# A change to a kernel

A Trainium2 kernel in raw Bass. Each change is traced through the code before it is run; then its result is given, and at the end why.

## The inputs

The reference program's inputs, by name, type and shape:

~~~text
r_dense: float32 [2048, 13]
r_sparse: int32 [2048, 26]
L0_rec_tables: float32 [26, 1250, 32]
L0_rec_lin_sparse_w: float32 [26, 1250]
L0_rec_lin_dense_w: float32 [13]
L0_rec_conv1_w: float32 [128, 676]
L0_rec_conv1_b: float32 [128]
L0_rec_conv2_w: float32 [128, 1664]
L0_rec_conv2_b: float32 [128]
L0_rec_cin_w: float32 [128, 1]
L0_rec_cin_b: float32 [1]
L0_rec_W1: float32 [845, 1024]
L0_rec_b1: float32 [1024]
L0_rec_W2: float32 [1024, 512]
L0_rec_b2: float32 [512]
L0_rec_W3: float32 [512, 256]
L0_rec_b3: float32 [256]
L0_rec_deep_w: float32 [256, 1]
L0_rec_deep_b: float32 [1]
L0_rec_bias: float32 [1]
~~~

## The kernel

This version passes the check below.

~~~python
from contextlib import ExitStack
import numpy as np
import concourse.bass as bass
from concourse import mybir
F32 = mybir.dt.float32
BF16 = mybir.dt.bfloat16
I32 = mybir.dt.int32
ALU = mybir.AluOpType
ACT = mybir.ActivationFunctionType
AX_X = mybir.AxisListType.X
P = 128
B, M, V, D, ND = 2048, 26, 1250, 32, 13
ROW = D + 1
TILES = B // P
STEP_D = 8
STEPS = D // STEP_D
COLS = STEP_D * P
CHUNK = 512
H = 64
PARTS = 3
PM = PARTS * M
PAIRS = M // 2
K1 = 3
F1N, F2N, F3N = 1024, 512, 256
KD = 7
DEEP_ROWS = M * ROW + ND
LAST_E = M * ROW - (KD - 1) * P
LAST_K = LAST_E + ND
GROUPS = B // CHUNK
HP_SLOTS = 4
UNITS = [0, 1, 2, 3, 4, "A", 5, ("K", 0), 6, ("K", 1), 7, ("K", 2), 8, 9, 10, 11, 12]
UNITS_LAST = list(range(PAIRS))
N_UNITS = len(UNITS)
N_PRODUCTS = PAIRS + K1
POS_A = UNITS.index("A")
PROLOGUE_UNITS = 1 + K1
def pair_rows():
    rows = [(k, p) for k in range(K1) for p in range(P)]
    free = {h: [r for r in rows if r[1] % M == h] for h in range(M)}
    second = {}
    for h in range(M):
        for gap in range(M // 2 + 1):
            m = (h + gap) % M
            if gap == M // 2 and h > m:
                continue
            own, other = (h, m) if free[h] else (m, h)
            second[free[own].pop(0)] = other
    assert len(second) == M * (M + 1) // 2
    return second
def is_product(unit):
    return unit != "A"
def products_before(units, pos):
    return sum(is_product(u) for u in units[:pos])
def build(nc, table, sparse, dense_t, lin_dense, pair_a, pair_b, w2rows, conv1_b, conv2_b, cin_w,
          scalars, W1, b1, W2, b2, W3, b3, deep_w, sel_first, sel_second, sel_pair, ident_b, ident_f,
          out):
    with ExitStack() as ctx:
        def sb(name, shape, dt=F32):
            return ctx.enter_context(nc.sbuf_tensor(name, shape, dt))
        def pb(name, shape, dt=F32):
            return ctx.enter_context(nc.psum_tensor(name, shape, dt))
        def sem(name):
            return ctx.enter_context(nc.semaphore(name))
        raw_idx = sb("raw_idx", [P, TILES, M], I32)
        field_base = sb("field_base", [P, TILES, M], I32)
        wrapped = sb("wrapped", [P, TILES, M])
        idx_all = sb("idx_all", [P, TILES, M], I32)
        idx_stage = sb("idx_stage", [P, M], I32)
        idb = sb("idb", [P, P], BF16)
        idf = sb("idf", [P, P])
        selA = sb("selA", [PM, P], BF16)
        selK = sb("selK", [PM, K1, P], BF16)
        selJ = sb("selJ", [PM, PAIRS, P], BF16)
        w1a = sb("w1a", [P, K1, P])
        w1b = sb("w1b", [P, K1, P])
        w1s = sb("w1s", [P, K1, P])
        w2s = sb("w2s", [P, PAIRS, H])
        bias1 = sb("bias1", [P, 1])
        bias2 = sb("bias2", [P, 1])
        wd1 = sb("wd1", [P, KD, F1N])
        wd2 = sb("wd2", [P, F1N // P, F2N])
        wd3 = sb("wd3", [P, F2N // P, F3N])
        bd1 = sb("bd1", [P, F1N // P])
        bd2 = sb("bd2", [P, F2N // P])
        bd3 = sb("bd3", [P, F3N // P])
        wdo = sb("wdo", [P, F3N // P])
        cw1 = sb("cw1", [H + ND, 1])
        cw2 = sb("cw2", [P, 1])
        sc3 = sb("sc3", [P, 3])
        bias_out = sb("bias_out", [P, 1])
        emb = sb("emb", [P, M, ROW])
        rem = sb("rem", [P, M, D])
        parts = sb("parts", [P, D, PM], BF16)
        deep_t = sb("deep_t", [P, KD, B])
        x0t = [sb(f"x0t{i}", [PM, COLS], BF16) for i in range(2)]
        first_both = sb("first_both", [P, 2, COLS])
        first = [first_both[:, i, :] for i in range(2)]
        xk_both = sb("xk_both", [P, 2, COLS])
        xk = [xk_both[:, i, :] for i in range(2)]
        r1_both = sb("r1_both", [P, 2, COLS])
        r1 = [r1_both[0:H, i, :] for i in range(2)]
        r2 = [sb(f"r2_{i}", [P, CHUNK]) for i in range(2)]
        hp_all = sb("hp_all", [P, HP_SLOTS, COLS])
        hp = [hp_all[:, i, :] for i in range(HP_SLOTS)]
        sum1 = sb("sum1", [H + ND, B])
        sum2 = sb("sum2", [P, B])
        tmp1 = sb("tmp1", [H, P])
        tmp2 = sb("tmp2", [P, P])
        lin_sum = sb("lin_sum", [P, TILES])
        h1 = hp_all[:, :, :].rearrange("p s (a n) -> p (s a) n", n=CHUNK)
        h2 = xk_both[:, :, :].rearrange("p s (a n) -> p (s a) n", n=CHUNK)
        h3 = [both[:, :, :].rearrange("p s n -> p (s n)") for both in (first_both, r1_both)]
        orow = r2[0][:, :]
        bc = [pb(f"bc{i}", [P, COLS]) for i in range(2)]
        xn = pb("xn", [P, COLS])
        y2 = pb("y2", [P, CHUNK])
        tr = pb("tr", [P, CHUNK])
        tr_b = tr[:, :].bitcast(BF16)
        idx_loaded = sem("idx_loaded")
        sel_loaded = sem("sel_loaded")
        w1_loaded = sem("w1_loaded")
        w2_loaded = sem("w2_loaded")
        deep_loaded = sem("deep_loaded")
        end_loaded = sem("end_loaded")
        iota_done = sem("iota_done")
        idx_step = sem("idx_step")
        w1_summed = sem("w1_summed")
        bias_summed = sem("bias_summed")
        idx_staged = sem("idx_staged")
        pool_held = sem("pool_held")
        gathered = sem("gathered")
        split = sem("split")
        lin_done = sem("lin_done")
        x0t_turned = sem("x0t_turned")
        x0t_copied = sem("x0t_copied")
        deep_turned = sem("deep_turned")
        deep_copied = sem("deep_copied")
        spread = sem("spread")
        first_copied = sem("first_copied")
        multiplied = sem("multiplied")
        contracted = sem("contracted")
        xn_read = sem("xn_read")
        y2_read = sem("y2_read")
        r1_reduced = sem("r1_reduced")
        r1_added = sem("r1_added")
        r2_reduced = sem("r2_reduced")
        r2_added = sem("r2_added")
        acc_ready = sem("acc_ready")
        act_done = sem("act_done")
        out_ready = sem("out_ready")
        row_ready = sem("row_ready")
        stored = sem("stored")
        def spread_by(s, pos):
            return s * N_UNITS + (PROLOGUE_UNITS + pos + 1)
        def product_by(s, pos, units=UNITS):
            return s * N_PRODUCTS + (K1 + products_before(units, pos + 1))
        def products_through(s):
            return s * N_PRODUCTS + K1
        SPLITS = 4
        GATHERED = 16 * M
        def over_tiles(eng, tile):
            tile(0, True, False)
            with eng.Fori(1, TILES - 1) as t:
                tile(t, False, False)
            tile(TILES - 1, False, True)
        block = ctx.enter_context(nc.Block())
        @block.sync
        def _(sp):
            sp.dma_start(raw_idx[:, :, :], sparse.rearrange("(t p) m -> p t m", p=P)).then_inc(idx_loaded, 16)
            for dst, src in ((idb[:, :], ident_b), (selA[:, :], sel_first),
                             (selK[:, :, :], sel_second), (selJ[:, :, :], sel_pair)):
                sp.dma_start(dst, src).then_inc(sel_loaded, 16)
            for dst, src in ((w1a[:, :, :], pair_a), (w1b[:, :, :], pair_b),
                             (bias1[:, :], conv1_b.rearrange("(p o) -> p o", o=1))):
                sp.dma_start(dst, src).then_inc(w1_loaded, 16)
            sp.dma_start(w2s[:, :, :], w2rows).then_inc(w2_loaded, 16)
            for c in range(2):
                sp.dma_start(bias2[H * c:H * c + H, :], conv2_b[H:2 * H].rearrange("(p o) -> p o", o=1)).then_inc(w2_loaded, 16)
            for dst, src in ((idf[:, :], ident_f),
                             (deep_t[LAST_E:LAST_K, KD - 1, :], dense_t),
                             (wd1[:, 0:KD - 1, :], W1[0:(KD - 1) * P, :].rearrange("(k p) n -> p k n", p=P)),
                             (wd1[0:LAST_K, KD - 1, :], W1[(KD - 1) * P:DEEP_ROWS, :]),
                             (wd2[:, :, :], W2.rearrange("(k p) n -> p k n", p=P)),
                             (wd3[:, :, :], W3.rearrange("(k p) n -> p k n", p=P)),
                             (bd1[:, :], b1),
                             (bd2[:, :], b2),
                             (bd3[:, :], b3)):
                sp.dma_start(dst, src).then_inc(deep_loaded, 16)
            for dst, src in ((wdo[:, :], deep_w),
                             (cw1[0:H, :], cin_w[0:H, :]), (cw2[0:H, :], cin_w[H:2 * H, :]),
                             (cw2[H:P, :], cin_w[H:2 * H, :]),
                             (cw1[H:H + ND, :], lin_dense.rearrange("(p o) -> p o", o=1)),
                             (sum1[H:H + ND, :], dense_t), (sc3[:, :], scalars)):
                sp.dma_start(dst, src).then_inc(end_loaded, 16)
            sp.wait_ge(row_ready, GROUPS)
            sp.dma_start(out.rearrange("(g n) -> g n", n=CHUNK),
                         orow[0:32 * (GROUPS - 1) + 1:32, :]).then_inc(stored, 16)
            sp.wait_ge(stored, 16)
        SEL_LOADED, W1_LOADED, W2_LOADED, DEEP_LOADED, END_LOADED = 64, 48, 48, 144, 112
        @block.gpsimd
        def _(pool):
            nc.gpsimd.iota(field_base[:, :, :], [[0, TILES], [V, M]], base=0, channel_multiplier=0).then_inc(iota_done, 1)
            def hold():
                pool.sem_inc(pool_held, 1)
            def gather(t):
                hold()
                nc.gpsimd.tensor_copy(idx_stage[:, :], idx_all[:, bass.ds(t, 1), :].rearrange("p a m -> p (a m)")).then_inc(idx_staged, 1)
                pool.wait_ge(idx_staged, t + 1)
                hold()
                for m in range(M):
                    nc.gpsimd.indirect_dma_start(
                        out=emb[:, m, :], out_offset=None, in_=table,
                        in_offset=bass.IndirectOffsetOnAxis(ap=idx_stage[:, m:m + 1], axis=0)).then_inc(gathered, 16)
            def split_parts(t):
                def part(i):
                    return parts[:, :, i * M:(i + 1) * M].rearrange("p d m -> p m d")
                pool.wait_ge(gathered, t * GATHERED + GATHERED)
                hold()
                nc.gpsimd.tensor_copy(part(0), emb[:, :, 0:D]).then_inc(split, 1)
                pool.wait_ge(split, t * SPLITS + 1)
                nc.gpsimd.tensor_tensor(rem[:, :, :], emb[:, :, 0:D], part(0), ALU.subtract).then_inc(split, 1)
                pool.wait_ge(split, t * SPLITS + 2)
                hold()
                nc.gpsimd.tensor_copy(part(1), rem[:, :, :]).then_inc(split, 1)
                pool.wait_ge(split, t * SPLITS + 3)
                nc.gpsimd.tensor_tensor(part(2), rem[:, :, :], part(1), ALU.subtract).then_inc(split, 1)
            pool.wait_ge(idx_step, 4)
            gather(0)
            split_parts(0)
            def next_tile(t):
                pool.wait_ge(split, t * SPLITS + SPLITS)
                pool.wait_ge(deep_turned, t * 2 + 2)
                pool.wait_ge(lin_done, t + 1)
                gather(t + 1)
                pool.wait_ge(x0t_turned, t * STEPS + STEPS)
                split_parts(t + 1)
            with pool.Fori(0, TILES - 1) as t:
                next_tile(t)
        @block.vector
        def _(dve):
            dve.wait_ge(idx_loaded, 16)
            nc.vector.tensor_scalar(wrapped[:, :, :], raw_idx[:, :, :], 0.0, float(V), ALU.is_lt, ALU.mult).then_inc(idx_step, 1)
            dve.wait_ge(idx_step, 1)
            nc.vector.tensor_tensor(wrapped[:, :, :], wrapped[:, :, :], raw_idx[:, :, :], ALU.add).then_inc(idx_step, 1)
            dve.wait_ge(idx_step, 2)
            nc.vector.tensor_scalar(wrapped[:, :, :], wrapped[:, :, :], 0.0, float(V - 1), ALU.max, ALU.min).then_inc(idx_step, 1)
            dve.wait_ge(idx_step, 3)
            dve.wait_ge(iota_done, 1)
            nc.vector.tensor_tensor(idx_all[:, :, :], wrapped[:, :, :], field_base[:, :, :], ALU.add).then_inc(idx_step, 1)
            dve.wait_ge(w1_loaded, W1_LOADED)
            nc.vector.tensor_tensor(w1s[:, :, :], w1a[:, :, :], w1b[:, :, :], ALU.add).then_inc(w1_summed, 1)
            dve.wait_ge(end_loaded, END_LOADED)
            nc.vector.tensor_reduce(bias_out[:, :], sc3[:, :], AX_X, ALU.add).then_inc(bias_summed, 1)
            def product(number, slot, ready, other):
                n, local = number
                dve.wait_ge(spread, ready)
                if local >= HP_SLOTS or not isinstance(n, int):
                    dve.wait_ge(contracted, n - HP_SLOTS + 1)
                nc.vector.tensor_tensor(hp[local % HP_SLOTS][:, :], bc[slot][:, :], other, ALU.mult).then_inc(multiplied, 1)
            dve.wait_ge(first_copied, 1)
            for k in range(K1):
                product((k, k), (1 + k) % 2, 2 + k, first[0][:, :])
            def reduce_r1(t, sl):
                s = t * STEPS + sl
                dve.wait_ge(xn_read, s + 1)
                if sl > 0:
                    if sl > 1 or not isinstance(t, int) or t > 0:
                        dve.wait_ge(r1_added, t * (STEPS - 1) + (sl - 1))
                    dst = tmp1[:, :]
                else:
                    dst = sum1[0:H, bass.ds(t * P, P)]
                nc.vector.tensor_reduce(dst, r1[sl % 2][:, :].rearrange("p (q b) -> p b q", b=P), AX_X, ALU.add).then_inc(r1_reduced, 1)
            def add_r1(t, sl):
                dve.wait_ge(r1_reduced, t * STEPS + (sl + 1))
                acc = sum1[0:H, bass.ds(t * P, P)]
                nc.vector.tensor_tensor(acc, acc, tmp1[:, :], ALU.add).then_inc(r1_added, 1)
            def reduce_r2(t, sl):
                s = t * STEPS + sl
                dve.wait_ge(y2_read, s + 1)
                if sl > 0:
                    if sl > 1 or not isinstance(t, int) or t > 0:
                        dve.wait_ge(r2_added, t * (STEPS - 1) + (sl - 1))
                    dst = tmp2[:, :]
                else:
                    dst = sum2[:, bass.ds(t * P, P)]
                nc.vector.tensor_reduce(dst, r2[sl % 2][:, :].rearrange("p (q b) -> p b q", b=P), AX_X, ALU.add).then_inc(r2_reduced, 1)
            def add_r2(t, sl):
                dve.wait_ge(r2_reduced, t * STEPS + (sl + 1))
                acc = sum2[:, bass.ds(t * P, P)]
                nc.vector.tensor_tensor(acc, acc, tmp2[:, :], ALU.add).then_inc(r2_added, 1)
            def tile(t, is_first, is_last):
                for sl in range(STEPS):
                    s = t * STEPS + sl
                    units = UNITS_LAST if is_last and sl == STEPS - 1 else UNITS
                    before = (t, sl - 1) if sl else (t - 1, STEPS - 1)
                    has_before = not (is_first and sl == 0)
                    dve.wait_ge(xn_read, s + 1)
                    for pos, unit in enumerate(units):
                        if unit == "A":
                            continue
                        if unit == ("K", 0):
                            dve.wait_ge(first_copied, s + 2)
                        other = xk[sl % 2] if isinstance(unit, int) else first[(sl + 1) % 2]
                        local = K1 + products_before(units, pos)
                        product((s * N_PRODUCTS + local, local + (0 if is_first and sl == 0 else HP_SLOTS)),
                                (sl + pos) % 2, spread_by(s, pos), other[:, :])
                        if pos == 1:
                            reduce_r1(t, sl)
                        if pos == 3 and sl:
                            add_r1(t, sl)
                        if pos == 6 and has_before:
                            reduce_r2(*before)
                        if pos == 8 and has_before and before[1]:
                            add_r2(*before)
                        if pos == 9 and sl == 0:
                            dve.wait_ge(gathered, t * GATHERED + GATHERED)
                            nc.vector.tensor_reduce(lin_sum[:, bass.ds(t, 1)], emb[:, :, D], AX_X, ALU.add).then_inc(lin_done, 1)
            over_tiles(dve, tile)
            reduce_r2(TILES - 1, STEPS - 1)
            add_r2(TILES - 1, STEPS - 1)
        N_ACC = (F1N + F2N + F3N) // P
        LAST_PRODUCT = product_by(TILES * STEPS - 1, PAIRS - 1, UNITS_LAST)
        @block.tensor
        def _(pe):
            def turn_x0(t, sl):
                for q in range(STEP_D):
                    last = nc.tensor.transpose(tr_b[0:PM, q * P:(q + 1) * P], parts[:, sl * STEP_D + q, :], idb[:, :])
                last.then_inc(x0t_turned, 1)
            def turn_deep(ks):
                numbers = emb[:, :, :].rearrange("p m e -> p (m e)")
                for i, k in enumerate(ks):
                    n = min(P, M * ROW - k * P)
                    last = nc.tensor.transpose(tr[0:n, i * P:(i + 1) * P], numbers[:, k * P:k * P + n], idf[:, :])
                last.then_inc(deep_turned, 1)
            def broadcast(unit, slot, sl):
                x = x0t[sl % 2] if isinstance(unit, int) else x0t[(sl + 1) % 2]
                sel = selJ[:, unit, :] if isinstance(unit, int) else selA[:, :] if unit == "A" else selK[:, unit[1], :]
                for c in range(2):
                    last = nc.tensor.matmul(bc[slot][:, c * CHUNK:(c + 1) * CHUNK], sel, x[:, c * CHUNK:(c + 1) * CHUNK],
                                            start=True, stop=True)
                last.then_inc(spread, 1)
            def contract(unit, slot):
                for c in range(2):
                    src = hp[slot][:, c * CHUNK:(c + 1) * CHUNK]
                    if isinstance(unit, int):
                        last = nc.tensor.matmul(y2[H * c:H * c + H, :], w2s[:, unit, :], src,
                                                start=(unit == 0), stop=(unit == PAIRS - 1))
                    else:
                        last = nc.tensor.matmul(xn[:, c * CHUNK:(c + 1) * CHUNK], w1s[:, unit[1], :], src,
                                                start=(unit[1] == 0), stop=(unit[1] == K1 - 1))
                last.then_inc(contracted, 1)
            pe.wait_ge(sel_loaded, SEL_LOADED)
            pe.wait_ge(split, SPLITS)
            turn_x0(0, 0)
            pe.wait_ge(x0t_copied, 1)
            broadcast("A", 0, -1)
            broadcast(("K", 0), 1, -1)
            pe.wait_ge(first_copied, 1)
            broadcast(("K", 1), 0, -1)
            pe.wait_ge(w1_summed, 1)
            for k in range(K1):
                pe.wait_ge(multiplied, k + 1)
                if k == 0:
                    broadcast(("K", 2), 1, -1)
                contract(("K", k), k % HP_SLOTS)
            pe.wait_ge(w2_loaded, W2_LOADED)
            pe.wait_ge(deep_loaded, DEEP_LOADED)
            def tile(t, is_first, is_last):
                def contract_unit(units, s, pos):
                    unit = units[pos]
                    if not is_product(unit):
                        return
                    pe.wait_ge(multiplied, product_by(s, pos, units))
                    if unit == 0 and not (isinstance(s, int) and s == 0):
                        pe.wait_ge(y2_read, s)
                    if unit == ("K", 0):
                        pe.wait_ge(xn_read, s + 1)
                    contract(unit, (K1 + products_before(units, pos)) % HP_SLOTS)
                for sl in range(STEPS):
                    s = t * STEPS + sl
                    final = is_last and sl == STEPS - 1
                    units = UNITS_LAST if final else UNITS
                    for pos, unit in enumerate(units):
                        if pos >= 2 and units[pos - 2] == "A":
                            pe.wait_ge(first_copied, s + 2)
                        elif pos >= 2:
                            pe.wait_ge(multiplied, product_by(s, pos - 2, units))
                        else:
                            pe.wait_ge(multiplied, products_through(s) + (pos - 1))
                        if pos == 0:
                            pe.wait_ge(x0t_copied, s + 1)
                        if unit == "A":
                            pe.wait_ge(x0t_copied, s + 2)
                        broadcast(unit, (sl + pos) % 2, sl)
                        if pos == 2 and not final:
                            if sl == STEPS - 1:
                                pe.wait_ge(split, t * SPLITS + 2 * SPLITS)
                                turn_x0(t + 1, 0)
                            else:
                                if sl == 1:
                                    pe.wait_ge(deep_copied, t * 2 + 2)
                                turn_x0(t, sl + 1)
                        if sl == 0 and pos == 6:
                            pe.wait_ge(gathered, t * GATHERED + GATHERED)
                            pe.wait_ge(x0t_copied, s + 2)
                            turn_deep(range(4))
                        if sl == 0 and pos == 10:
                            pe.wait_ge(deep_copied, t * 2 + 1)
                            turn_deep(range(4, KD))
                        if pos >= 2:
                            contract_unit(units, s, pos - 2)
                        elif not (is_first and sl == 0):
                            contract_unit(UNITS, s - 1, N_UNITS - 2 + pos)
                if is_last:
                    for pos in range(PAIRS - 2, PAIRS):
                        contract_unit(UNITS_LAST, TILES * STEPS - 1, pos)
            over_tiles(pe, tile)
            def deep_group(g, is_first):
                cols = bass.ds(g * CHUNK, CHUNK)
                base = g * N_ACC
                def layer(at, tiles, weights, rows, rhs, inputs):
                    for m in range(tiles):
                        a = at + m
                        if not (is_first and a < 2):
                            pe.wait_ge(act_done, base + (a - 1))
                        for k in range(rows):
                            if m == 0 and inputs is not None:
                                pe.wait_ge(act_done, base + (inputs + k + 1))
                            kp = LAST_K if inputs is None and k == rows - 1 else P
                            last = nc.tensor.matmul(bc[a % 2][:, 0:CHUNK], weights[0:kp, k, m * P:(m + 1) * P],
                                                    rhs(k, kp), start=(k == 0), stop=(k == rows - 1))
                        last.then_inc(acc_ready, 1)
                layer(0, F1N // P, wd1, KD, lambda k, kp: deep_t[0:kp, k, cols], None)
                layer(F1N // P, F2N // P, wd2, F1N // P, lambda k, kp: h1[:, k, :], 0)
                layer((F1N + F2N) // P, F3N // P, wd3, F2N // P, lambda k, kp: h2[:, k, :], F1N // P)
            pe.wait_ge(multiplied, LAST_PRODUCT)
            pe.wait_ge(deep_copied, 2 * TILES)
            deep_group(0, True)
            with pe.Fori(1, GROUPS) as g:
                deep_group(g, False)
            pe.wait_ge(end_loaded, END_LOADED)
            pe.wait_ge(xn_read, TILES * STEPS)
            pe.wait_ge(r1_reduced, TILES * STEPS)
            pe.wait_ge(r1_added, TILES * (STEPS - 1))
            pe.wait_ge(r2_added, TILES * (STEPS - 1))
            pe.wait_ge(lin_done, TILES)
            terms = [(cw1[:, :], sum1[:, :]), (cw2[:, :], sum2[:, :])]
            terms += [(wdo[:, k:k + 1], h3[k]) for k in range(F3N // P)]
            for n, (w, x) in enumerate(terms):
                if n == 2:
                    pe.wait_ge(act_done, GROUPS * N_ACC)
                for g in range(GROUPS):
                    nc.tensor.matmul(xn[32 * g:32 * g + 1, 0:CHUNK], w, x[:, g * CHUNK:(g + 1) * CHUNK],
                                     start=(n == 0), stop=False, skip_group_check=True)
            for c in range(CHUNK // P):
                for g in range(GROUPS):
                    t = g * (CHUNK // P) + c
                    last = nc.tensor.matmul(xn[32 * g:32 * g + 1, c * P:(c + 1) * P], lin_sum[:, t:t + 1], idf[:, :],
                                            start=False, stop=True, skip_group_check=True)
            last.then_inc(out_ready, 1)
        @block.scalar
        def _(act):
            act.wait_ge(w1_loaded, W1_LOADED)
            def copy_x0(s, sl):
                act.wait_ge(x0t_turned, s + 1)
                nc.scalar.activation(x0t[sl % 2][:, :], tr_b[0:PM, :], ACT.Copy).then_inc(x0t_copied, 1)
            def read_xn(slot):
                nc.scalar.activation(xk[slot][0:H, :], xn[0:H, :], ACT.Sigmoid, bias=bias1[0:H, :])
                nc.scalar.activation(xk[slot][H:P, :], xn[0:H, :], ACT.Sigmoid, bias=bias1[0:H, :])
                nc.scalar.activation(r1[slot][:, :], xn[H:P, :], ACT.Sigmoid, bias=bias1[H:P, :]).then_inc(xn_read, 1)
            def read_y2(s, slot, count, is_early):
                act.wait_ge(contracted, count)
                if not is_early:
                    act.wait_ge(r2_reduced, s - 1)
                nc.scalar.activation(r2[slot][:, :], y2[:, :], ACT.Sigmoid, bias=bias2[:, :]).then_inc(y2_read, 1)
            copy_x0(0, 0)
            act.wait_ge(spread, 1)
            nc.scalar.activation(first[0][:, :], bc[0][:, :], ACT.Copy).then_inc(first_copied, 1)
            act.wait_ge(contracted, K1)
            read_xn(0)
            act.wait_ge(w2_loaded, W2_LOADED)
            def tile(t, is_first, is_last):
                for sl in range(STEPS):
                    s = t * STEPS + sl
                    start = is_first and sl == 0
                    if not start:
                        read_y2(s - 1, (sl + 1) % 2, products_through(s), is_first and sl <= 2)
                    if is_last and sl == STEPS - 1:
                        continue
                    act.wait_ge(spread, s * N_UNITS + PROLOGUE_UNITS)
                    copy_x0(s + 1, sl + 1)
                    act.wait_ge(spread, spread_by(s, POS_A))
                    if not start:
                        act.wait_ge(multiplied, products_through(s - 1) if not (is_first and sl == 1) else K1)
                    slot = (sl + POS_A) % 2
                    nc.scalar.activation(first[(sl + 1) % 2][:, :], bc[slot][:, :], ACT.Copy).then_inc(first_copied, 1)
                    if sl == 0:
                        for half in range(2):
                            act.wait_ge(deep_turned, t * 2 + (half + 1))
                            cols = bass.ds(t * P, P)
                            if half == 0:
                                nc.scalar.activation(deep_t[:, 0:4, cols], tr[:, :].rearrange("p (k b) -> p k b", b=P),
                                                     ACT.Copy).then_inc(deep_copied, 1)
                            else:
                                nc.scalar.activation(deep_t[:, 4:6, cols], tr[:, 0:2 * P].rearrange("p (k b) -> p k b", b=P), ACT.Copy)
                                nc.scalar.activation(deep_t[0:LAST_E, 6, cols], tr[0:LAST_E, 2 * P:3 * P],
                                                     ACT.Copy).then_inc(deep_copied, 1)
                    act.wait_ge(contracted, product_by(s, UNITS.index(("K", K1 - 1))))
                    if not start:
                        act.wait_ge(multiplied, products_through(s))
                        act.wait_ge(r1_reduced, s)
                    read_xn((sl + 1) % 2)
            over_tiles(act, tile)
            read_y2(TILES * STEPS - 1, (TILES * STEPS - 1) % 2, LAST_PRODUCT, False)
            def deep_group(g):
                base = g * N_ACC
                a = 0
                for tiles, bias, dst in ((F1N // P, bd1, h1), (F2N // P, bd2, h2), (F3N // P, bd3, None)):
                    for m in range(tiles):
                        act.wait_ge(acc_ready, base + (a + 1))
                        to = dst[:, m, :] if dst is not None else h3[m][:, bass.ds(g * CHUNK, CHUNK)]
                        nc.scalar.activation(to, bc[a % 2][:, 0:CHUNK], ACT.Tanh, bias=bias[:, m:m + 1]).then_inc(act_done, 1)
                        a += 1
            act.wait_ge(deep_loaded, DEEP_LOADED)
            act.wait_ge(r1_reduced, TILES * STEPS)
            with act.Fori(0, GROUPS) as g:
                deep_group(g)
            act.wait_ge(bias_summed, 1)
            act.wait_ge(out_ready, 1)
            for g in range(GROUPS):
                r = slice(32 * g, 32 * g + 1)
                nc.scalar.activation(orow[r, :], xn[r, 0:CHUNK], ACT.Identity, bias=bias_out[r, :]).then_inc(row_ready, 1)
def kernel(r_dense, r_sparse, L0_rec_tables, L0_rec_lin_sparse_w, L0_rec_lin_dense_w, L0_rec_conv1_w,
           L0_rec_conv1_b, L0_rec_conv2_w, L0_rec_conv2_b, L0_rec_cin_w, L0_rec_cin_b, L0_rec_W1, L0_rec_b1,
           L0_rec_W2, L0_rec_b2, L0_rec_W3, L0_rec_b3, L0_rec_deep_w, L0_rec_deep_b, L0_rec_bias):
    import concourse.bacc as _bacc
    from concourse import mybir as _mybir
    from concourse.bass_utils import run_bass_kernel_spmd as _run
    f = np.asarray
    table = np.concatenate([f(L0_rec_tables).reshape(M * V, D), f(L0_rec_lin_sparse_w).reshape(M * V, 1)], axis=1)
    w1t = np.concatenate([f(L0_rec_conv1_w).T, np.zeros((1, P), np.float32)])
    row_a = np.full((P, K1), M * M)
    row_b = np.full((P, K1), M * M)
    second = pair_rows()
    for (k, p), m in second.items():
        h = p % M
        row_a[p, k] = h * M + m
        if m != h:
            row_b[p, k] = m * M + h
    w2 = f(L0_rec_conv2_w)[H:].reshape(H, H, PAIRS, 2).transpose(3, 1, 2, 0).reshape(P, PAIRS, H)
    deep1 = np.zeros((DEEP_ROWS, F1N), np.float32)
    deep1[:M * ROW].reshape(M, ROW, F1N)[:, :D] = f(L0_rec_W1)[:M * D].reshape(M, D, F1N)
    deep1[M * ROW:] = f(L0_rec_W1)[M * D:]
    bf = _mybir.dt.np(_mybir.dt.bfloat16)
    sel_first = np.zeros((PARTS, M, P), bf)
    sel_second = np.zeros((PARTS, M, K1, P), bf)
    sel_pair = np.zeros((PARTS, M, PAIRS, P), bf)
    for p in range(P):
        sel_first[:, p % M, p] = 1
        for j in range(PAIRS):
            sel_pair[:, 2 * j + p // H, j, p] = 1
    for (k, p), m in second.items():
        sel_second[:, m, k, p] = 1
    ins = {
        "table": table, "sparse": f(r_sparse), "dense_t": f(r_dense).T, "lin_dense": f(L0_rec_lin_dense_w),
        "pair_a": w1t[row_a], "pair_b": w1t[row_b], "w2rows": w2, "conv1_b": f(L0_rec_conv1_b),
        "conv2_b": f(L0_rec_conv2_b), "cin_w": f(L0_rec_cin_w),
        "scalars": np.tile(np.concatenate([f(L0_rec_cin_b), f(L0_rec_deep_b), f(L0_rec_bias)]), (P, 1)),
        "W1": deep1, "b1": f(L0_rec_b1).reshape(-1, P).T, "W2": f(L0_rec_W2), "b2": f(L0_rec_b2).reshape(-1, P).T, "W3": f(L0_rec_W3),
        "b3": f(L0_rec_b3).reshape(-1, P).T, "deep_w": f(L0_rec_deep_w).reshape(-1, P).T,
        "sel_first": sel_first.reshape(PM, P), "sel_second": sel_second.reshape(PM, K1, P),
        "sel_pair": sel_pair.reshape(PM, PAIRS, P),
        "ident_b": np.eye(P, dtype=bf), "ident_f": np.eye(P, dtype=np.float32),
    }
    nc = _bacc.Bacc("TRN2", target_bir_lowering=False, num_devices=1)
    arrays, args = {}, []
    for name, a in ins.items():
        a = np.ascontiguousarray(a)
        arrays[name] = a
        args.append(nc.dram_tensor(name, a.shape, _mybir.dt.from_np(a.dtype), kind="ExternalInput").ap())
    args.append(nc.dram_tensor("result", (B,), _mybir.dt.float32, kind="ExternalOutput").ap())
    build(nc, *args)
    r = _run(nc, [arrays], core_ids=[0])
    return r.results[0]["result"]
~~~

## The check

Each version is built for the chip and then run in the instruction-level simulator with its race detector on. The run must end, and the outputs must be finite and agree with the reference within bounds. A version can fail by a data race, a semaphore race, a deadlock, NaN or inf, wrong values, a read of memory that it has not written, or a refusal by the build. The simulator fills memory that was never written with NaN and refuses most reads of bytes that still belong to an earlier tile.

## Change 1, to the kernel above

~~~diff
--- before.py
+++ after.py
@@ -31,6 +31,10 @@
 UNITS = [0, 1, 2, 3, 4, "A", 5, ("K", 0), 6, ("K", 1), 7, ("K", 2), 8, 9, 10, 11, 12]
 UNITS_LAST = list(range(PAIRS))
 N_UNITS = len(UNITS)
+BY_DMA = [1, 3, 6, 7, 9, 11]
+N_SPREADS = N_UNITS - len(BY_DMA)
+XB_SLOTS = 3
+PER_SLOT = len(BY_DMA) // XB_SLOTS
 N_PRODUCTS = PAIRS + K1
 POS_A = UNITS.index("A")
 PROLOGUE_UNITS = 1 + K1
@@ -51,6 +55,10 @@
     return unit != "A"
 def products_before(units, pos):
     return sum(is_product(u) for u in units[:pos])
+def is_spread(unit):
+    return unit not in BY_DMA
+def spreads_before(units, pos):
+    return sum(is_spread(u) for u in units[:pos])
 def build(nc, table, sparse, dense_t, lin_dense, pair_a, pair_b, w2rows, conv1_b, conv2_b, cin_w,
           scalars, W1, b1, W2, b2, W3, b3, deep_w, sel_first, sel_second, sel_pair, ident_b, ident_f,
           out):
@@ -61,9 +69,6 @@
             return ctx.enter_context(nc.psum_tensor(name, shape, dt))
         def sem(name):
             return ctx.enter_context(nc.semaphore(name))
-        raw_idx = sb("raw_idx", [P, TILES, M], I32)
-        field_base = sb("field_base", [P, TILES, M], I32)
-        wrapped = sb("wrapped", [P, TILES, M])
         idx_all = sb("idx_all", [P, TILES, M], I32)
         idx_stage = sb("idx_stage", [P, M], I32)
         idb = sb("idb", [P, P], BF16)
@@ -71,8 +76,6 @@
         selA = sb("selA", [PM, P], BF16)
         selK = sb("selK", [PM, K1, P], BF16)
         selJ = sb("selJ", [PM, PAIRS, P], BF16)
-        w1a = sb("w1a", [P, K1, P])
-        w1b = sb("w1b", [P, K1, P])
         w1s = sb("w1s", [P, K1, P])
         w2s = sb("w2s", [P, PAIRS, H])
         bias1 = sb("bias1", [P, 1])
@@ -102,8 +105,18 @@
         r2 = [sb(f"r2_{i}", [P, CHUNK]) for i in range(2)]
         hp_all = sb("hp_all", [P, HP_SLOTS, COLS])
         hp = [hp_all[:, i, :] for i in range(HP_SLOTS)]
+        xb = [sb(f"xb{i}", [P, COLS]) for i in range(XB_SLOTS)]
+        rows = nc.dram_tensor("x0_rows", (2, M, COLS), F32, kind="Internal").ap()
         sum1 = sb("sum1", [H + ND, B])
         sum2 = sb("sum2", [P, B])
+        IDX_N = TILES * M
+        def at_start(n, first_col, shape):
+            return sum2[:, first_col:first_col + n].rearrange(shape[0], **shape[1])
+        raw_idx = at_start(IDX_N, 0, ("p (t m) -> p t m", {"m": M})).bitcast(I32)
+        field_base = at_start(IDX_N, IDX_N, ("p (t m) -> p t m", {"m": M})).bitcast(I32)
+        wrapped = at_start(IDX_N, 2 * IDX_N, ("p (t m) -> p t m", {"m": M}))
+        w1a = at_start(K1 * P, 3 * IDX_N, ("p (k o) -> p k o", {"k": K1}))
+        w1b = at_start(K1 * P, 3 * IDX_N + K1 * P, ("p (k o) -> p k o", {"k": K1}))
         tmp1 = sb("tmp1", [H, P])
         tmp2 = sb("tmp2", [P, P])
         lin_sum = sb("lin_sum", [P, TILES])
@@ -137,6 +150,8 @@
         deep_copied = sem("deep_copied")
         spread = sem("spread")
         first_copied = sem("first_copied")
+        rows_written = sem("rows_written")
+        filled = [sem(f"filled{i}") for i in range(XB_SLOTS)]
         multiplied = sem("multiplied")
         contracted = sem("contracted")
         xn_read = sem("xn_read")
@@ -151,7 +166,9 @@
         row_ready = sem("row_ready")
         stored = sem("stored")
         def spread_by(s, pos):
-            return s * N_UNITS + (PROLOGUE_UNITS + pos + 1)
+            return s * N_SPREADS + (PROLOGUE_UNITS + spreads_before(UNITS, pos + 1))
+        def bc_slot(sl, units, pos):
+            return (sl * N_SPREADS + spreads_before(units, pos)) % 2
         def product_by(s, pos, units=UNITS):
             return s * N_PRODUCTS + (K1 + products_before(units, pos + 1))
         def products_through(s):
@@ -192,6 +209,44 @@
                              (cw1[H:H + ND, :], lin_dense.rearrange("(p o) -> p o", o=1)),
                              (sum1[H:H + ND, :], dense_t), (sc3[:, :], scalars)):
                 sp.dma_start(dst, src).then_inc(end_loaded, 16)
+            def write_rows(s, sl):
+                sp.wait_ge(first_copied, s + 1)
+                sp.dma_start(rows[sl % 2, :, :], first[sl % 2][0:M, :]).then_inc(rows_written, 16)
+            def fill(s, sl, n, is_first):
+                u, slot = BY_DMA[n], n % XB_SLOTS
+                if n == 0:
+                    sp.wait_ge(rows_written, s * 16 + 16)
+                before = BY_DMA[n - XB_SLOTS]
+                if n >= XB_SLOTS:
+                    sp.wait_ge(multiplied, product_by(s, UNITS.index(before)))
+                elif not is_first:
+                    sp.wait_ge(multiplied, product_by(s - 1, UNITS.index(before)))
+                sp.dma_start(xb[slot][:, :], rows[sl % 2, 2 * u:2 * u + 2, :].unsqueeze(1).to_broadcast([2, H, COLS])
+                             ).then_inc(filled[slot], 16)
+            write_rows(0, 0)
+            for n in range(XB_SLOTS):
+                fill(0, 0, n, True)
+            def tile(t, is_first, is_last):
+                for sl in range(STEPS):
+                    s = t * STEPS + sl
+                    final = is_last and sl == STEPS - 1
+                    for n in range(XB_SLOTS, len(BY_DMA)):
+                        u = BY_DMA[n - XB_SLOTS]
+                        if final:
+                            sp.wait_ge(multiplied, product_by(s, UNITS_LAST.index(u), UNITS_LAST))
+                            sp.dma_start(xb[n % XB_SLOTS][:, :],
+                                         rows[sl % 2, 2 * BY_DMA[n]:2 * BY_DMA[n] + 2, :].unsqueeze(1).to_broadcast([2, H, COLS])
+                                         ).then_inc(filled[n % XB_SLOTS], 16)
+                        else:
+                            fill(s, sl, n, False)
+                    if final:
+                        continue
+                    for slot in range(XB_SLOTS):
+                        sp.wait_ge(filled[slot], s * (16 * PER_SLOT) + 16 * PER_SLOT)
+                    write_rows(s + 1, sl + 1)
+                    for n in range(XB_SLOTS):
+                        fill(s + 1, sl + 1, n, False)
+            over_tiles(sp, tile)
             sp.wait_ge(row_ready, GROUPS)
             sp.dma_start(out.rearrange("(g n) -> g n", n=CHUNK),
                          orow[0:32 * (GROUPS - 1) + 1:32, :]).then_inc(stored, 16)
@@ -251,15 +306,15 @@
             nc.vector.tensor_tensor(w1s[:, :, :], w1a[:, :, :], w1b[:, :, :], ALU.add).then_inc(w1_summed, 1)
             dve.wait_ge(end_loaded, END_LOADED)
             nc.vector.tensor_reduce(bias_out[:, :], sc3[:, :], AX_X, ALU.add).then_inc(bias_summed, 1)
-            def product(number, slot, ready, other):
+            def product(number, spread_rows, other):
                 n, local = number
-                dve.wait_ge(spread, ready)
                 if local >= HP_SLOTS or not isinstance(n, int):
                     dve.wait_ge(contracted, n - HP_SLOTS + 1)
-                nc.vector.tensor_tensor(hp[local % HP_SLOTS][:, :], bc[slot][:, :], other, ALU.mult).then_inc(multiplied, 1)
+                nc.vector.tensor_tensor(hp[local % HP_SLOTS][:, :], spread_rows, other, ALU.mult).then_inc(multiplied, 1)
             dve.wait_ge(first_copied, 1)
             for k in range(K1):
-                product((k, k), (1 + k) % 2, 2 + k, first[0][:, :])
+                dve.wait_ge(spread, 2 + k)
+                product((k, k), bc[(1 + k) % 2][:, :], first[0][:, :])
             def reduce_r1(t, sl):
                 s = t * STEPS + sl
                 dve.wait_ge(xn_read, s + 1)
@@ -302,8 +357,15 @@
                             dve.wait_ge(first_copied, s + 2)
                         other = xk[sl % 2] if isinstance(unit, int) else first[(sl + 1) % 2]
                         local = K1 + products_before(units, pos)
+                        if is_spread(unit):
+                            dve.wait_ge(spread, spread_by(s, pos))
+                            spread_rows = bc[bc_slot(sl, units, pos)]
+                        else:
+                            n = BY_DMA.index(unit)
+                            spread_rows = xb[n % XB_SLOTS]
+                            dve.wait_ge(filled[n % XB_SLOTS], s * (16 * PER_SLOT) + 16 * (n // XB_SLOTS + 1))
                         product((s * N_PRODUCTS + local, local + (0 if is_first and sl == 0 else HP_SLOTS)),
-                                (sl + pos) % 2, spread_by(s, pos), other[:, :])
+                                spread_rows[:, :], other[:, :])
                         if pos == 1:
                             reduce_r1(t, sl)
                         if pos == 3 and sl:
@@ -381,17 +443,24 @@
                     final = is_last and sl == STEPS - 1
                     units = UNITS_LAST if final else UNITS
                     for pos, unit in enumerate(units):
-                        if pos >= 2 and units[pos - 2] == "A":
-                            pe.wait_ge(first_copied, s + 2)
-                        elif pos >= 2:
-                            pe.wait_ge(multiplied, product_by(s, pos - 2, units))
-                        else:
-                            pe.wait_ge(multiplied, products_through(s) + (pos - 1))
                         if pos == 0:
                             pe.wait_ge(x0t_copied, s + 1)
                         if unit == "A":
                             pe.wait_ge(x0t_copied, s + 2)
-                        broadcast(unit, (sl + pos) % 2, sl)
+                        if is_spread(unit):
+                            earlier = [q for q in range(pos) if is_spread(units[q])]
+                            if len(earlier) >= 2:
+                                q = earlier[-2]
+                                if units[q] == "A":
+                                    pe.wait_ge(first_copied, s + 2)
+                                else:
+                                    pe.wait_ge(multiplied, product_by(s, q, units))
+                            elif is_first and sl == 0:
+                                pe.wait_ge(multiplied, K1 - 1 + len(earlier))
+                            else:
+                                q = [q for q in range(N_UNITS) if is_spread(UNITS[q])][len(earlier) - 2]
+                                pe.wait_ge(multiplied, product_by(s - 1, q))
+                            broadcast(unit, bc_slot(sl, units, pos), sl)
                         if pos == 2 and not final:
                             if sl == STEPS - 1:
                                 pe.wait_ge(split, t * SPLITS + 2 * SPLITS)
@@ -487,12 +556,13 @@
                         read_y2(s - 1, (sl + 1) % 2, products_through(s), is_first and sl <= 2)
                     if is_last and sl == STEPS - 1:
                         continue
-                    act.wait_ge(spread, s * N_UNITS + PROLOGUE_UNITS)
+                    act.wait_ge(spread, s * N_SPREADS + PROLOGUE_UNITS)
                     copy_x0(s + 1, sl + 1)
                     act.wait_ge(spread, spread_by(s, POS_A))
                     if not start:
                         act.wait_ge(multiplied, products_through(s - 1) if not (is_first and sl == 1) else K1)
-                    slot = (sl + POS_A) % 2
+                        act.wait_ge(rows_written, s * 16)
+                    slot = bc_slot(sl, UNITS, POS_A)
                     nc.scalar.activation(first[(sl + 1) % 2][:, :], bc[slot][:, :], ACT.Copy).then_inc(first_copied, 1)
                     if sl == 0:
                         for half in range(2):
~~~

### Trace

1. Hunks, in order.
 - Constants: `BY_DMA = [1, 3, 6, 7, 9, 11]`, `N_SPREADS = 11`, `XB_SLOTS = 3`, `PER_SLOT = 2`.
 - Helpers `is_spread` and `spreads_before`.
 - `raw_idx`, `field_base`, `wrapped`, `w1a` and `w1b` lose their own SBUF and become views of `sum2`.
 - New `xb0..2`, each [128, 1024] fp32, and DRAM `rows` (2, 26, 1024).
 - New semaphores `rows_written` and `filled[0..2]`.
 - `spread_by` counts by `UNITS`; `bc_slot` replaces `(sl + pos) % 2`.
 - The sync queue gains `write_rows`, `fill` and a tile loop.
 - Vector: `product` takes its spread operand directly, from `bc` or `xb`.
 - TensorE: broadcasts only for spread units, with new waits.
 - ScalarE: new spread thresholds, a `rows_written` wait and a new slot.

2. Space. Net growth is 12288 - 4992 - 3072 = 4224 bytes, so the total matters.
 - idx_all, idx_stage, idb, idf: 2536. selA, selK, selJ: 4352, giving 6888.
 - w1s, w2s, bias1, bias2: 4872, giving 11760. wd1, wd2, wd3: 49152, giving 60912.
 - bd1..3, wdo, cw1, cw2, sc3, bias_out: 88, giving 61000.
 - emb, rem, parts: 11752, giving 72752. deep_t: 57344, giving 130096.
 - x0t: 4096; first, xk, r1: 24576; r2: 4096; hp: 16384. This gives 179248.
 - xb: 12288; sum1 and sum2: 16384; tmp1 and tmp2: 1024; lin_sum: 64. The total is 209008.
 The Trainium skill's SBUF page leaves about 208 KiB, so about 3,800 bytes remain. It fits, even with small tensors padded.

3. Views in `sum2`. `IDX_N` is 416. The last view ends at 3*416 + 768 = 2016, within 2048 columns, and the views are disjoint. Could `reduce_r2` overwrite them early? Its first write to `sum2` is in step s=1, after `y2_read` 1. That read follows contractions, which follow `w1_summed` 1 and the gathers, which follow `idx_step` 4. Each old reader has completed by that chain. `iota` writes `field_base` before `iota_done`, which Vector awaits. This closes.

4. DRAM rows. Partition p of `first` holds field p % 26, so partitions 0 to 25 are the fields in order. Unit u reads rows 2u and 2u+1, each repeated 64 times, the same layout as `sel_pair` (`2 * j + p // H`). The source is [2, 64, 1024] against a [128, 1024] destination: equal element counts, and a source may repeat. Whether the builder insists on equal dimensions is not printed. Read after write: `fill` n=0 waits `rows_written >= s*16+16`, the full increment, and the later fills follow on the same issuing queue. Overwrite: `write_rows(s + 1)` comes after all three `filled` waits at s*32+32, so all reads through step s have landed.

5. Can `first` be overwritten while the row DMA reads it? At step s ScalarE writes `first[(sl+1)%2]`, last used for step s-1, whose row write brings `rows_written` to s*16. The line `act.wait_ge(rows_written, s * 16)` covers exactly that.

6. `xb` slots. Units 1, 3, 6 fill slots 0, 1, 2 first; units 7, 9, 11 fill them again. The second fill waits for the product of `BY_DMA[n-3]`. For n=0..2 of the next step the negative index gives 7, 9, 11 of the previous step, the right readers. Vector waits s*32+16 or s*32+32. The next increment on the same semaphore is issued only after a product that itself awaited the previous full value, so increments do not mix. Sync trip s=0: fills 1, 3, 6; then 7 after product 1; 9 after product 3; 11 after product 6; then `first_copied >= 2` for the next rows. ScalarE gives that from "A" at position 5, which needs none of the later fills. No cycle there.

7. `bc` slots, ordinary steps. Spread positions in `UNITS` are 0, 2, 4, 5(A), 6, 7, 9, 11, 12, 14, 16: eleven. The prologue used slots 0, 1, 0, 1. Step 0 starts at slot 0 with `multiplied >= 2`, the reader of K1, and then 3 for slot 1. Step 1 starts at slot 1; `[...][-2]` is position 14 (unit 10), which had index 9 in step 0 and slot 1. The match holds. For K0 at position 7, `earlier[-2]` is "A", and `first_copied >= s+2` closes it. The step stride of 8*11 is even, so parity by `sl` holds in the loop.

8. ScalarE thresholds. Before copying to `x0t`, it waits `s*11 + 4`, all broadcasts through step s-1. For "A", `spread_by(s, 5)` is 11s+4+4, and A is the fourth spread. Correct. ScalarE skips the final step's A.

9. Does `spread_by` hold in the final step, where `units` is `UNITS_LAST`? Its body is `s * N_SPREADS + (PROLOGUE_UNITS + spreads_before(UNITS, pos + 1))`, with no `units` argument, while Vector calls `spread_by(s, pos)` with a position in `UNITS_LAST`. The old count, pos+1, was the same for either list. Spread units in the last list are 0, 2, 4, 5, 8, 10, 12: seven. Let b = 127*11 + 4 = 1401, the value after step 126.
 - pos 0, 2, 4: waits b+1, b+2, b+3; right.
 - pos 5 (unit 5): `UNITS[0:6]` has 0, 2, 4, A, so b+4; right by chance.
 - pos 8 (unit 8): `UNITS[0:9]` has six, b+6; the true count is b+5.
 - pos 10 (unit 10): `UNITS[0:11]` has seven, b+7; the true count is b+6.
 - pos 12 (unit 12): `UNITS[0:13]` has nine, b+9; the true count is b+7.

10. Follow it through. TensorE's broadcast of unit 10 needs only the product of unit 5, so `spread` reaches b+6 and Vector multiplies unit 8. The broadcast of unit 12 needs product 8, so `spread` reaches b+7 and Vector multiplies unit 10. Unit 11 comes from `xb`. Then unit 12 waits `spread >= 1410` while the counter stops at 1408. Could any later instruction raise it? Only `broadcast` increments `spread`, and no broadcast follows; `deep_group` increments `acc_ready`. TensorE's closing `contract_unit` for position 12 and `pe.wait_ge(multiplied, LAST_PRODUCT)` both need Vector's missing product. ScalarE's last `read_y2` needs `contracted` at `LAST_PRODUCT`, and sync stands at `row_ready`. All are stuck.

11. Remaining places. `final` in the sync loop uses `product_by(s, ..., UNITS_LAST)`, which is right. TensorE's `product_by(s, q, units)` passes the list too. The `hp` ring and the `contracted` waits keep their old counts. In the final step `bc_slot(sl, units, pos)` agrees between TensorE and Vector.

12. Weighing. The hang is certain on every schedule that reaches step 127, and no race or bad value was found before it. The one smaller risk is a build objection to the DMA's unequal shapes. The forecast is a deadlock: Vector waits for two spreads that are never issued.

Verdict before the run: it deadlocks (chance of passing: 3 in 100).

### Result

The version deadlocked.

~~~text
DeadlockException: Deadlock detected!
simulate(): machine quiescent with 13 timeline(s) still parked — deadlock:
  The program has branches, so an instruction said to be still to come may never run.
  Core 0: DVE is stuck at I-1621 (EventSemaphore, just before kernel.py:313): spread (Sem119) is 704 and must be >= 706. Everything found on this core that adds to it has run; PE I-2944 (Matmult, kernel.py:401) is the last in program order.
  Core 0: ACT is stuck at I-3611 (EventSemaphore, just before kernel.py:544): contracted (Sem126) is 1023 and must be >= 1024. PE I-2953 (Matmult, kernel.py:408) would add 1, but comes 1 instruction after I-2952, where PE is stuck.
  Core 0: SP is stuck at I-385 (DMACopy, kernel.py:251): row_ready (Sem136) is 0 and must be >= 4. ACT I-3690 (Activation, kernel.py:602) would add 1, but comes 38 instructions after I-3611, where ACT is stuck; 3 more instructions would add to it.
  Core 0: PL is stuck at I-3708 (EventSemaphore): barrier_Pool_Activation_PE_DVE_SP_gather (Sem96) is 0 and must be >= 4. ACT I-3699 (Drain, just after kernel.py:602) would add 1, but comes 43 instructions after I-3611, where ACT is stuck; 3 more instructions would add to it.
  Core 0: PE is stuck at I-2952 (Matmult, kernel.py:408): multiplied (Sem125) is 1023 and must be >= 1024. DVE I-1622 (TensorTensor, kernel.py:313) would add 1, but comes 1 instruction after I-1621, where DVE is stuck.
~~~

## Trying a fix

Steps 9 and 10 found it, but 64 steps run, not 128: the last is s=63, base 63*11+4 = 697. Seven spreads give 704; `spread_by` counts nine, hence 706. The count must follow the list walked, so `spread_by` needs Vector's `units`.

~~~diff
--- before.py
+++ after.py
@@ -166,6 +166,6 @@
         row_ready = sem("row_ready")
         stored = sem("stored")
-        def spread_by(s, pos):
-            return s * N_SPREADS + (PROLOGUE_UNITS + spreads_before(UNITS, pos + 1))
+        def spread_by(s, pos, units=UNITS):
+            return s * N_SPREADS + (PROLOGUE_UNITS + spreads_before(units, pos + 1))
         def bc_slot(sl, units, pos):
             return (sl * N_SPREADS + spreads_before(units, pos)) % 2
@@ -359,5 +359,5 @@
                         local = K1 + products_before(units, pos)
                         if is_spread(unit):
-                            dve.wait_ge(spread, spread_by(s, pos))
+                            dve.wait_ge(spread, spread_by(s, pos, units))
                             spread_rows = bc[bc_slot(sl, units, pos)]
                         else:
~~~

In the last step Vector now waits for 702, 703 and 704 at units 8, 10 and 12, the exact counts of their broadcasts. ScalarE calls `spread_by` only for "A" in steps that use `UNITS`, so its counts stay. No memory or increment is added. The deep layers and the output row have not yet run; their `bc` and `first_both` reuse follows `LAST_PRODUCT`, after the row DMA. A hidden fault there is possible but unlikely. Chance of passing: 94 in 100.

The patched version passed the check.

The run confirms the counts: Vector now passes all seven spreads of the last step, and the deep layers and the output row, which the hang had hidden, pass too. The patch cures the fault with three changed lines, adds no order and gives up nothing of the change. The only other call of `spread_by` is ScalarE's for "A", in steps that walk `UNITS`, so no other place needs mending. The patched version was not run on a chip.

## Why change 1 failed

The rule comes from the code: a wait must not ask for more than the semaphore's value plus all the increments that can still come. Before the change, `spread_by` used `pos + 1`, which is the same count for either list, so a position in `UNITS_LAST` did no harm. A chip would hang too; the Trainium skill's "Debugging Trainium Hangs" page names unsatisfiable semaphore waits as a cause.

The trace in hindsight. Steps 9 and 10 decided it, with the right cause and the right shortfall of two, but with a wrong step count.
- Step 7, "The step stride of 8*11 is even": `STEPS` is 4, so the stride is 44, also even.
- Step 9, "b = 127*11 + 4 = 1401, the value after step 126": the last step is 63, so b = 697, the value after step 62.
- Step 10, "waits `spread >= 1410` while the counter stops at 1408": the wait is for 706 and the counter stops at 704.
- Step 10, "TensorE's broadcast of unit 10 needs only the product of unit 5": that is its own wait, but the contraction of unit 7 comes before it in TensorE's order and waits for product 7. Vector makes product 7 before unit 8, so the count still reaches 703.
- Step 12, "every schedule that reaches step 127": the step is 63.

The failing run already settles the build doubts of steps 2, 4 and 12: the space and the broadcast DMA's shapes were accepted. The patched version's pass bears out step 12's "no race or bad value was found before it".

To carry over. When a wait count changes from a plain position to a count over a unit list, check every caller that runs a different list, and compare the last wait with the value that the counter has after all the increments of the final step.
